# A change to a kernel

A Trainium2 kernel in raw Bass. Each change is traced through the code before it is run; then its result is given, and at the end why.

## The inputs

From the reference program:

~~~python
kernel_name = 'mk_xattn_ffn_d4_seqx_r8_9af2fc'
~~~

The reference program's inputs, by name, type and shape:

~~~text
x: float32 [16, 256, 128]
ctx_512: float32 [16, 1601, 64]
L0_xattn_Wk: float32 [128, 128]
L0_xattn_bk: float32 [128]
L0_xattn_Wq: float32 [128, 128]
L0_xattn_bq: float32 [128]
L0_xattn_Wv: float32 [128, 128]
L0_xattn_bv: float32 [128]
L0_xattn_Wck: float32 [64, 128]
L0_xattn_bck: float32 [128]
L0_xattn_Wcq: float32 [128, 128]
L0_xattn_bcq: float32 [128]
L0_xattn_Wcv: float32 [64, 128]
L0_xattn_bcv: float32 [128]
L0_xattn_Wp: float32 [128, 128]
L0_xattn_bp: float32 [128]
L0_ffn_hasher_w: float32 [32, 128]
L0_ffn_keys: float32 [32, 32]
L0_ffn_values_down: float32 [32, 128, 32]
L0_ffn_values_up: float32 [32, 32, 128]
L0_ffn_scale: float32 [1]
L1_xattn_Wq: float32 [128, 128]
L1_xattn_Wkv: float32 [256, 64]
L1_xattn_Wo: float32 [128, 128]
L1_ffn_w1: float32 [512, 128]
L1_ffn_conv_w: float32 [512, 1, 3]
L1_ffn_conv_b: float32 [512]
L1_ffn_w2: float32 [128, 512]
L2_xattn_ln1_g: float32 [128]
L2_xattn_ln1_b: float32 [128]
L2_xattn_ln2_g: float32 [128]
L2_xattn_ln2_b: float32 [128]
L2_xattn_a1_wq: float32 [16, 128, 32]
L2_xattn_a1_wk: float32 [16, 128, 32]
L2_xattn_a1_wv: float32 [16, 128, 32]
L2_xattn_a1_li1_w: float32 [512, 128]
L2_xattn_a1_li1_b: float32 [128]
L2_xattn_a1_lnx_g: float32 [128]
L2_xattn_a1_lnx_b: float32 [128]
L2_xattn_a1_lny_g: float32 [128]
L2_xattn_a1_lny_b: float32 [128]
L2_xattn_a1_ln3_g: float32 [128]
L2_xattn_a1_ln3_b: float32 [128]
L2_xattn_a1_li2_w: float32 [128, 512]
L2_xattn_a1_li2_b: float32 [512]
L2_xattn_a1_li3_w: float32 [512, 128]
L2_xattn_a1_li3_b: float32 [128]
L2_xattn_a2_wq: float32 [16, 128, 32]
L2_xattn_a2_wk: float32 [16, 64, 32]
L2_xattn_a2_wv: float32 [16, 64, 32]
L2_xattn_a2_li1_w: float32 [512, 128]
L2_xattn_a2_li1_b: float32 [128]
L2_xattn_a2_lnx_g: float32 [128]
L2_xattn_a2_lnx_b: float32 [128]
L2_xattn_a2_lny_g: float32 [64]
L2_xattn_a2_lny_b: float32 [64]
L2_xattn_a2_ln3_g: float32 [128]
L2_xattn_a2_ln3_b: float32 [128]
L2_xattn_a2_li2_w: float32 [128, 512]
L2_xattn_a2_li2_b: float32 [512]
L2_xattn_a2_li3_w: float32 [512, 128]
L2_xattn_a2_li3_b: float32 [128]
L2_ffn_Wg: float32 [8, 128]
L2_ffn_ln_scale: float32 [8, 128]
L2_ffn_ln_bias: float32 [8, 128]
L2_ffn_W1: float32 [8, 128, 32]
L2_ffn_b1: float32 [8, 32]
L2_ffn_W2: float32 [8, 32, 128]
L2_ffn_b2: float32 [8, 128]
L3_xattn_Wq: float32 [128, 128]
L3_xattn_bq: float32 [128]
L3_xattn_Wk: float32 [64, 128]
L3_xattn_bk: float32 [128]
L3_xattn_Wv: float32 [64, 128]
L3_xattn_bv: float32 [128]
L3_xattn_Wo: float32 [128, 128]
L3_xattn_bo: float32 [128]
L3_ffn_Wg: float32 [16, 128]
L3_ffn_We_gate: float32 [16, 64, 128]
L3_ffn_We_up: float32 [16, 64, 128]
L3_ffn_We_down: float32 [16, 128, 64]
L3_ffn_Ws_gate: float32 [256, 128]
L3_ffn_Ws_up: float32 [256, 128]
L3_ffn_Ws_down: float32 [128, 256]
L3_ffn_Wsg: float32 [1, 128]
~~~

## The kernel

This version passes the check below. Parts that the changes do not touch are left out, as marked.

~~~python
from contextlib import ExitStack
import concourse.bass as bass
from concourse import mybir
F32 = mybir.dt.float32
BF16 = mybir.dt.bfloat16
U32 = mybir.dt.uint32
ALU = mybir.AluOpType
ACT = mybir.ActivationFunctionType
AX = mybir.AxisListType
P = 128
BATCH, TOK, C, CC, NKEY = 16, 256, 128, 64, 1601
HEADS = 16
QUADS = HEADS // 4
QT = TOK // P
FTOK = 512
FT = FTOK // P
FSTEPS = BATCH * TOK // FTOK
# ... lines 18 to 29 left out
class Sems:
    def __init__(self, nc, ctx, stage, names):
        self.work = {n: ctx.enter_context(nc.semaphore(f"{stage}_{n}")) for n in names + ["iter_done"]}
        self.go = {e: ctx.enter_context(nc.semaphore(f"{stage}_go_{e}")) for e in ("pe", "act", "dve", "pool")}
    def __getitem__(self, name):
        return self.work[name]
    def end_iteration(self, eng, who):
        eng.drain().then_inc(self["iter_done"], 1)
        eng.wait_ge(self.go[who], 1)
        eng.sem_clear(self.go[who])
    def next_iteration(self, sp):
        sp.wait_ge(self["iter_done"], 4)
        nums = sorted(s.num for s in self.work.values())
        if nums[-1] - nums[0] + 1 == len(nums):
            sp.sem_clear(range(nums[0], nums[-1] + 1))
        else:
            for s in self.work.values():
                sp.sem_clear(s)
        for s in self.go.values():
            sp.sem_inc(s, 1)
class Chain:
    def __init__(self, eng, sem):
        self.eng, self.sem, self.n = eng, sem, 0
    def __call__(self, ins):
        ins.then_inc(self.sem, 1)
        self.n += 1
        self.eng.wait_ge(self.sem, self.n)
class Mem:
    def __init__(self, nc, ctx, stage):
        self.nc, self.ctx, self.stage = nc, ctx, stage
    def __call__(self, name, shape, dt=F32):
        return self.ctx.enter_context(self.nc.sbuf_tensor(f"{self.stage}_{name}", shape, dt))
def load_weights(nc, ctx, stage, pairs, prepare=None):
# ... lines 63 to 76 left out
def ln_stats(dve, S, L, tiles, rows=None):
    for t, x in enumerate(tiles):
        ins = dve.bn_stats(L.st[0:x.shape[0], t, :], x)
    L.chain(ins)
    for t, x in enumerate(tiles):
        ins = dve.bn_aggr(L.mv[0:x.shape[0], t, :], L.st[0:x.shape[0], t, :])
    ins.then_inc(S["ln_var"], 1)
    L.count += 1
    dve.wait_ge(S["ln_rstd"], L.count)
def ln_apply(dve, L, t, out, x):
    n = x.shape[0]
    return dve.tensor_scalar(out, x, L.mv[0:n, t, 0:1], L.rs[0:n, t, 0:1], ALU.subtract, ALU.mult)
def ln_rstd(pool, S, L, k, nt):
    pool.wait_ge(S["ln_var"], k + 1)
    pool.tensor_scalar(L.ve[:, 0:nt, :], L.mv[:, 0:nt, 1:2], EPS, None, ALU.add).then_inc(S["ln_eps"], 1)
    pool.wait_ge(S["ln_eps"], k + 1)
    pool.tensor_tensor(L.rs[:, 0:nt, :], L.ve[:, 0:nt, :], L.mh[:, 0:nt, :], ALU.pow).then_inc(S["ln_rstd"], 1)
LN_SEMS = ["ln_var", "ln_eps", "ln_rstd"]
# ... lines 95 to 97 left out
        self.st = sb("ln_st", [P, n, 6])
        self.mv = sb("ln_mv", [P, n, 2])
# ... lines 100 to 105 left out
    def begin(self, chain):
        self.chain, self.count = chain, 0
# ... lines 108 to 110 left out
        self.tiles, self.chunks = key_tiles(nk), key_chunks(nk)
# ... lines 112 to 119 left out
        self.S4, self.bank, self.ident = G.S4, G.bank, G.ident
# ... lines 121 to 136 left out
    steps = [(s, g, t) for s in sources for g in range(QUADS) for t in range(s.T)]
    end = len(steps)
    at, units_at = {}, {}
# ... lines 140 to 191 left out
    plan = []
    for n in range(max([end - 1] * with_core + [LAG8 - 1] + list(at) + list(units_at)) + 1):
        units = units_at.get(n, [])
# ... lines 195 to 253 left out
        j, rest = k // 2 % 2, k // 4
        return rest % QT, j, k % 2, rest // QT
def attention8(nc, G, stage, x_in, x_out, w, with_self):
# ... lines 257 to 267 left out
    with ExitStack() as ctx:
        sb = Mem(nc, ctx, stage)
# ... lines 270 to 273 left out
        x_res, res = sb("x_res", [P, QT, C]), sb("res", [P, QT, C])
# ... lines 275 to 286 left out
        L = LnMem(sb, QT)
# ... lines 288 to 291 left out
        W_sb = {n: sb(n, list(w[n].shape)) for n in names_w + names_b}
        by_dim = sb("by_dim", [P, P])
        turned = {n: sb(f"{n}_by_dim", list(w[n].shape)) for n in names_w if n[0:2] in ("wq", "wk")}
# ... lines 295 to 299 left out
        S = Sems(nc, ctx, stage, ["x_in", "ctx_in", "ahead_in", "x_res_in", "ln_done", "side_ps", "side_done", "part0", "left",
                                  "part1", "part2", "parts_out", "stacked_first", "stacked_rest", "max_in0", "max_in1", "max_scores0", "max_scores1",
                                  "max_taken", "max_rows", "scores0", "scores1", "probs", "masked", "pv", "heads_out",
                                  "x_out", "dve_own"] + LN_SEMS)
# ... lines 304 to 312 left out
        load_weights(nc, ctx, stage, [(W_sb[n][...], w[n]) for n in names_w + names_b], prepare)
        s_bias = ctx.enter_context(nc.semaphore(f"{stage}_bias"))
# ... lines 315 to 546 left out
        def seg_dve(dve, plan, n_turns, p, prev, cur, nxt, ahead):
            chain = Chain(dve, S["dve_own"])
            for e in plan:
                if e.kind == "unit":
                    qt, j, a, c = e.s.unit8(e.k)
                    bank = max_bank[e.u % 3]
# ... lines 553 to 645 left out
        with nc.Block() as block:
            @block.sync
            def _(sp):
                batches(sp, seg_sync)
            @block.tensor
            def _(pe):
                batches(pe, seg_pe)
            @block.scalar
            def _(act):
                batches(act, seg_act)
            @block.vector
            def _(dve):
                batches(dve, seg_dve)
            @block.gpsimd
            def _(pool):
# ... lines 661 to 679 left out
def schedule32(s, with_tail, with_core, with_next, with_ahead):
    steps = [(g, j) for g in range(QUADS) for j in range(len(s.pairs))]
    n_steps, per_quad = len(steps), len(s.pairs)
    at, units_at = {}, {}
    def put(i, slot, kind, **k):
        at.setdefault((i, slot), []).append(Ev(kind, **k))
    def prepare(i, slot, nxt, kind, **k):
        ahead = i < 0
        if with_next if nxt or ahead else with_core:
            i += n_steps * ahead
            where, key = (units_at, i) if kind == "unit" else (at, (i, slot))
# ... lines 691 to 707 left out
    else:
# ... lines 709 to 718 left out
        for quad in range(1, QUADS + 1):
# ... lines 720 to 723 left out
            slots = [i for i, n in ((-1, 5), (0, 5), (2, 5), (3, 5), (4, 4), (5, 4)) for _ in range(n)]
# ... lines 725 to 730 left out
    plan = []
    last = max([n_steps - 1] * with_core + [LAG32 - 1] * with_tail + [i for i, _ in at] + list(units_at))
    for i in range(last + 1):
        units, k = units_at.get(i, []), i - LAG32
# ... lines 735 to 797 left out
def heads32(nc, G, stage, x_in, x1_out, x_out, w, own):
    nk, cy = (TOK, C) if own else (NKEY, CC)
    s = Source32(nk, own)
    T = s.T
# ... lines 802 to 804 left out
    with ExitStack() as ctx:
        sb = Mem(nc, ctx, stage)
        x_sb = [sb(f"x{p}", [P, QT, C]) for p in range(2)]
        x_res, res = sb("x_res", [P, QT, C]), sb("res", [P, QT, C])
# ... lines 809 to 828 left out
        ones, ones_b = sb("ones", [P, D32]), sb("ones_b", [P, P], BF16)
        names_w = ["wq", "b_out", "lnx_g", "lnx_b"] + ["ln1_g", "ln1_b"] * own
        names_y = ["wk", "wv", "lny_g", "lny_b"]
        W_sb = {n: sb(n, list(w[n].shape)) for n in names_w}
        W_sb.update({n: sb(n, [P] + list(w[n].shape)[1:]) for n in names_y})
        w_out = sb("w_out", [P, QUADS, C])
        L = LnMem(sb, QT if own else T + QT)
# ... lines 836 to 839 left out
        S = Sems(nc, ctx, stage, ["x_in", "ctx_in", "ahead_in", "x_res_in", "x1", "x1_out", "ln_stats", "ln_done", "side_ps",
                                  "side_done", "cast", "max_scores0", "max_scores1", "max_taken", "max_rows", "scores0",
                                  "scores1", "scores2", "scores3", "probs", "added", "kept", "sums", "heads_out", "normed",
                                  "x_out", "dve_own", "ln_minus", "ln_shift"] + LN_SEMS)
# ... lines 844 to 855 left out
        load_weights(nc, ctx, stage, [(W_sb[n][...], w[n]) for n in names_w] + w_rows, prepare)
# ... lines 857 to 902 left out
        def seg_pe(pe, plan, p, prev, cur, nxt, ahead, then):
            for e in plan:
                if e.kind == "unit":
                    h, qt, c = s.unit32(e.k)
                    bank = max_bank[e.u % 2]
# ... lines 908 to 959 left out
                if e.kind == "sums":
# ... lines 961 to 964 left out
                    for h in range(4):
                        both = added[0:n, e.i % ADDS32, h, :] if t1 - t0 == 2 else probs[0:n, e.i % BUFS32, h, 0, :]
# ... lines 967 to 1027 left out
        def seg_act(act, plan, p, prev, cur, nxt, ahead, then):
            for e in plan:
# ... lines 1030 to 1051 left out
                if e.kind in SIDE32 and e.kind != "proj" and not (own and e.kind in ("turn", "v")):
# ... lines 1053 to 1066 left out
                    if e.kind == "ctx":
                        pairs = s.pairs[4 * e.j:4 * e.j + 4]
                        n = sum(t1 - t0 == 2 for t0, t1 in pairs) * P
                        ins = act.activation(yT[p][:, 4 * P * e.j:4 * P * e.j + n], side_bank[:, 0:n], ACT.Identity,
                                             bias=W_sb["lny_b"][:, 0:1], scale=W_sb["lny_g"][:, 0:1])
# ... lines 1072 to 1083 left out
        def seg_dve(dve, plan, p, prev, cur, nxt, ahead, then):
# ... lines 1085 to 1094 left out
            def apply(n, outs, xs):
# ... lines 1096 to 1099 left out
            for e in plan:
                if e.kind == "unit":
                    h, qt, c = s.unit32(e.k)
                    n, bank = s.chunks[c][1], max_bank[e.u % 2]
# ... lines 1104 to 1219 left out
        with nc.Block() as block:
            @block.sync
            def _(sp):
                batches(sp, seg_sync)
            @block.tensor
            def _(pe):
                batches(pe, seg_pe)
            @block.scalar
            def _(act):
                batches(act, seg_act)
            @block.vector
            def _(dve):
                batches(dve, seg_dve)
            @block.gpsimd
            def _(pool):
                batches(pool, seg_pool)
def token_tiles(x):
    return x.rearrange("b t c -> (b t) c").rearrange("(s t p) c -> s p t c", t=FT, p=P)
# ... lines 1238 to 1240 left out
def flat(t):
    return t.rearrange("p t c -> p (t c)")
def transpose_tiles(pe, bank, tiles, ident):
    for t, tile in enumerate(tiles):
        ins = pe.transpose(bank[0:tile.shape[1], t * P:(t + 1) * P], tile, ident[:, :])
    return ins
def mlp32(nc, G, stage, xo_in, skip_in, add_in, out, w, last_ln):
    KH = w["li2_w"].shape[1] // P
    with ExitStack() as ctx:
        sb = Mem(nc, ctx, stage)
        banks = Banks(G).all
        names_w = ["li2_w", "li2_b", "li3_w", "li3_b", "ln3_g", "ln3_b"] + ["ln2_g", "ln2_b"] * last_ln
        W_sb = {n: sb(n, list(w[n].shape)) for n in names_w}
        xo, skip, add, xn = (sb(n, [P, FT, C]) for n in ("xo", "skip", "add", "xn"))
        nT = sb("nT", [C, FTOK])
        hT = sb("hT", [P, KH, FTOK])
        L = LnMem(sb, FT)
        S = Sems(nc, ctx, stage, ["xo_in", "skip_in", "add_in", "xn", "xnT_ps", "nT", "h_ps", "h", "y_ps", "res",
                                  "x_out", "dve_own"] + LN_SEMS)
        load_weights(nc, ctx, stage, [(W_sb[n][...], w[n]) for n in names_w], L.prepare)
        with nc.Block() as block:
            @block.sync
            def _(sp):
# ... lines 1264 to 1269 left out
                    sp.dma_start(token_tiles(out)[i], xn[:, :, :]).then_inc(S["x_out"], 16)
# ... lines 1271 to 1273 left out
            def _(pe):
# ... lines 1275 to 1289 left out
            def _(act):
                with act.Fori(0, FSTEPS) as i:
# ... lines 1292 to 1294 left out
                    for k in range(KH):
                        act.wait_ge(S["h_ps"], k + 1)
                        act.activation(hT[:, k, :], banks[k], ACT.Gelu,
                                       bias=W_sb["li2_b"][:, k:k + 1]).then_inc(S["h"], 1)
                    S.end_iteration(act, "act")
            @block.vector
            def _(dve):
# ... lines 1302 to 1319 left out
                        dve.tensor_tensor(flat(xn[:, :, :]), flat(skip[:, :, :]), banks[5], ALU.add).then_inc(S["res"], 1)
# ... lines 1321 to 1334 left out
            def _(pool):
# ... lines 1336 to 1349 left out
def expert_plan(kind, nh):
    slots = {}
# ... lines 1352 to 1362 left out
        for pos, event in EXPERT_EVENTS[kind]:
            slots.setdefault(i * nh + pos, []).append((event, i, 0))
    return [e for n in sorted(slots) for e in slots[n]]
def experts(nc, G, stage, x_in, out, w, kind):
    K_TOP = {"hash": 4, "top1": 1, "shared": 2}[kind]
    E = {"hash": 32, "top1": 8, "shared": 16}[kind]
    EG = E + (kind == "shared")
    NH = w["w_down"].shape[1]
    top1 = kind == "top1"
    PARTS = 1 if top1 else 3
    TURNS = 3
    with ExitStack() as ctx:
        sb = Mem(nc, ctx, stage)
        banks = Banks(G).all
        names_w = {"hash": ["hasher", "keys", "scale"], "top1": ["gate", "ln_scale", "ln_bias", "b1", "b2"],
                   "shared": ["gate", "w_gate"]}[kind] + ["w_up", "w_down", "iota"]
        W_sb = {n: sb(n, list(w[n].shape)) for n in names_w}
        spread = sb("spread", [PARTS * EG, NH * P])
        spread_g = spread if top1 else sb("spread_b", [PARTS * EG, NH * P], BF16)
        ident_b = sb("ident_b", [P, P], BF16)
        x = [sb(f"x{j}", [P, FT, C]) for j in range(4)]
        res = [sb(f"res{j}", [P, FT, C]) for j in range(2)]
        z = [sb(f"z{j}", [P, FT, C]) for j in range(2)]
        xh = [sb(f"xh{j}", [P, FT, C]) for j in range(2)] if top1 else None
        zT = [sb(f"zT{j}", [C, FTOK]) for j in range(TURNS)]
# ... lines 1388 to 1395 left out
        gates, rest = sb("gates", [P, FT, EG]), sb("rest", [P, FT, EG])
# ... lines 1397 to 1400 left out
        L = LnMem(sb, FT)
        S = Sems(nc, ctx, stage, ["x_in0", "x_in1", "x_in2", "x_in3", "z", "xh", "xz", "zT_ps", "zT", "xhT_ps", "xhT", "hash_ps",
                                  "hash", "logits_ps", "logits", "best", "weight", "gates", "parts", "gT_ps", "gT", "up_ps",
                                  "act", "h", "down", "res", "x_out0", "x_out1", "dve_own", "pool_own"] + LN_SEMS)
# ... lines 1405 to 1407 left out
        load_weights(nc, ctx, stage, [(W_sb[n][...], w[n]) for n in names_w]
                     + [(spread[j * EG:(j + 1) * EG, :], w["spread"]) for j in range(PARTS)], prepare)
        if top1:
            s_bias = ctx.enter_context(nc.semaphore(f"{stage}_bias"))
            HID = NH * P // E
            with nc.Block() as block:
                @block.tensor
                def _(pe):
# ... lines 1416 to 1422 left out
                def _(dve):
# ... lines 1424 to 1426 left out
                    for e in range(E):
                        w1 = W_sb["w_up"][:, e * HID:(e + 1) * HID]
                        dve.tensor_scalar(w1, w1, W_sb["ln_scale"][:, e:e + 1], None, ALU.mult)
        keys = W_sb["keys" if kind == "hash" else "gate"]
        plan = expert_plan(kind, NH)
# ... lines 1432 to 1439 left out
        with nc.Block() as block:
            @block.sync
            def _(sp):
# ... lines 1443 to 1453 left out
            def _(pe):
                for event, i, k in plan:
# ... lines 1456 to 1486 left out
                        transpose_tiles(pe, banks[0], [z[i % 2][:, t, :] for t in range(FT)], G.ident).then_inc(S["zT_ps"], 1)
                    if event == "hash":
                        pe.wait_ge(S["zT"], i + 1)
                        pe.matmul(banks[0][0:32, :], W_sb["hasher"][:, :], zT[i % TURNS][:, :],
                                  start=True, stop=True).then_inc(S["hash_ps"], 1)
                    if event == "logits":
                        if kind == "hash":
                            pe.wait_ge(S["hash"], i + 1)
                        else:
                            pe.wait_ge(S["zT"], i + 1)
# ... lines 1497 to 1501 left out
                    if event == "again_turn":
                        pe.wait_ge(S["xh"], i + 1)
                        pe.wait_ge(S["logits"], i + 1)
                        transpose_tiles(pe, banks[0], [xh[i % 2][:, t, :] for t in range(FT)], G.ident).then_inc(S["xhT_ps"], 1)
                    if event == "gates_turn":
                        pe.wait_ge(S["logits"], i + 1)
                        if top1:
                            pe.wait_ge(S["gates"], i + 1)
                            pe.wait_ge(S["xhT"], i + 1)
                            transpose_tiles(pe, banks[0], [gates[:, t, :] for t in range(FT)], G.ident).then_inc(S["gT_ps"], 1)
# ... lines 1512 to 1519 left out
            def _(act):
                for event, i, k in plan:
# ... lines 1522 to 1531 left out
                    if event in ("turned", "again_turned", "gates_turned") and i >= TURNS:
                        act.wait_ge(S["down"], (i - TURNS) * NH + 1)
                        act.wait_ge(S["up_ps"], (i - TURNS + 1) * NH)
                    if event == "turned":
                        act.wait_ge(S["zT_ps"], i + 1)
                        act.activation(zT[i % TURNS][:, :], banks[0], ACT.Copy).then_inc(S["zT"], 1)
                    if event == "hashed":
                        act.wait_ge(S["hash_ps"], i + 1)
                        act.activation(hashT[:, :], banks[0][0:32, :], ACT.Copy).then_inc(S["hash"], 1)
                    if event == "again_turned":
                        act.wait_ge(S["xhT_ps"], i + 1)
                        act.activation(xhT[i % TURNS][:, :], banks[0], ACT.Copy).then_inc(S["xhT"], 1)
# ... lines 1544 to 1549 left out
                    if event == "gates_turned":
                        act.wait_ge(S["gT_ps"], i + 1)
                        act.activation(gatesT[i % TURNS][:, :], banks[0][0:PARTS * EG, :], ACT.Copy).then_inc(S["gT"], 1)
                S.end_iteration(act, "act")
            @block.vector
            def _(dve):
# ... lines 1556 to 1558 left out
                for event, i, k in plan:
                    kk = i * NH + k
                    if event == "hidden":
                        dve.wait_ge(S["act"], kk + 1)
                        if kk >= 4:
                            dve.wait_ge(S["down"], kk - 3)
# ... lines 1565 to 1567 left out
                        dve.tensor_tensor(hT[:, kk % 4, :], a, tb[1], ALU.mult).then_inc(S["h"], 1)
                    if event == "out":
                        dve.wait_ge(S["down"], (i + 1) * NH)
                        if i >= 2:
                            dve.wait_ge(S[f"x_out{i % 2}"], 16 * (i // 2))
# ... lines 1573 to 1578 left out
                        ins.then_inc(S["res"], 1)
                    if event in ("ln", "ln_again"):
                        if event == "ln":
                            dve.wait_ge(S[f"x_in{i % 4}"], 16 * (i // 4 + 1))
# ... lines 1583 to 1592 left out
                        ins.then_inc(S["ln_var"], 1)
                    if event in ("apply", "apply_again"):
                        dve.wait_ge(S["ln_rstd"], n_ln * i + 1 + (event == "apply_again"))
                        if i >= 2:
                            dve.wait_ge(S["zT_ps" if event == "apply" else "xhT_ps"], i - 1)
                            if event == "apply" and kind == "hash":
                                dve.wait_ge(S["xz"], i - 1)
                        to, src = (z, x[i % 4]) if event == "apply" else (xh, z[i % 2])
                        for t in range(FT):
                            ins = ln_apply(dve, L, t, to[i % 2][:, t, :], src[:, t, :])
                        ins.then_inc(S["z" if event == "apply" else "xh"], 1)
                    if event == "pick":
# ... lines 1605 to 1608 left out
                        dve.tensor_copy(flat(logits[:, :, :]), banks[0][:, 0:FT * EG]).then_inc(S["logits"], 1)
# ... lines 1610 to 1615 left out
                        if not top1:
                            dve.tensor_tensor(shifted[:, :, :], best[:, :, :], best[:, :, 0:1].to_broadcast([P, FT, 8]),
                                              ALU.subtract).then_inc(S["best"], 1)
# ... lines 1619 to 1626 left out
                        else:
                            chain(dve.tensor_tensor(term[:, :, :, :], numbers.to_broadcast([P, FT, K_TOP, E]),
                                                    best_f[:, :, 0:K_TOP, :].to_broadcast([P, FT, K_TOP, E]), ALU.is_equal))
                    if event == "gates":
# ... lines 1631 to 1633 left out
                        chain(dve.tensor_reduce(total[:, :, :], weight[:, :, 0:K_TOP], AX.X, ALU.add))
                        if kind == "shared":
                            chain(dve.tensor_scalar(sig[:, :, :], sig[:, :, :], 1.0, None, ALU.add))
                            dve.reciprocal(gates[:, :, E:EG], sig[:, :, :])
                        chain(dve.reciprocal(inv[:, :, :], total[:, :, :]))
                        chain(dve.tensor_tensor(share[:, :, :, 0], weight[:, :, :], inv[:, :, :].to_broadcast([P, FT, 8]), ALU.mult))
                        chain(dve.tensor_tensor(term[:, :, :, :], term[:, :, :, :],
                                                share[:, :, 0:K_TOP, :].to_broadcast([P, FT, K_TOP, E]), ALU.mult))
                        dve.tensor_reduce(gates[:, :, 0:E], term[:, :, :, :].rearrange("p t k e -> p t e k"), AX.X,
                                          ALU.add).then_inc(S["gates"], 1)
                S.end_iteration(dve, "dve")
            @block.gpsimd
            def _(pool):
                chain = Chain(pool, S["pool_own"])
                for event, i, k in plan:
                    if event in ("ln", "ln_again"):
                        ln_rstd(pool, S, L, n_ln * i + (event == "ln_again"), FT)
                    if event == "apply" and kind == "hash":
                        pool.wait_ge(S["z"], i + 1)
                        pool.tensor_tensor(flat(x[i % 4][:, :, :]), flat(x[i % 4][:, :, :]), flat(z[i % 2][:, :, :]),
                                           ALU.add).then_inc(S["xz"], 1)
                    if event == "parts":
                        pool.wait_ge(S["gates"], i + 1)
                        if i >= 1:
                            pool.wait_ge(S["gT_ps"], i)
                        part = [gate_parts[:, :, j * EG:(j + 1) * EG] for j in range(3)]
                        chain(pool.tensor_copy(part[0], gates[:, :, :]))
                        chain(pool.tensor_tensor(rest[:, :, :], gates[:, :, :], part[0], ALU.subtract))
                        chain(pool.tensor_copy(part[1], rest[:, :, :]))
                        chain(pool.tensor_tensor(rest[:, :, :], rest[:, :, :], part[1], ALU.subtract))
# ... lines 1664 to 1694 stand in the diff
            def _(pe):
# ... lines 1696 to 1701 stand in the diff
                both = [W_sb["w1"][:, :], W_sb["w2"][:, :, :].rearrange("p k c -> p (k c)")]
# ... lines 1703 to 1820 stand in the diff
    x = [d["x"]] + [scratch(f"x_after_{i}") for i in range(7)] + [out]
    own_x1, own_xo, mid_x, cross_xo = (scratch(n) for n in ("own_x1", "own_xo", "mid_x", "cross_xo"))
    attention8(nc, G, "a0", x[0], x[1], sub("a0_"), True)
    experts(nc, G, "f0", x[1], x[2], sub("f0_"), "hash")
    attention8(nc, G, "a1", x[2], x[3], sub("a1_"), False)
    bit_ffn(nc, G, "f1", x[3], x[4], sub("f1_"))
    heads32(nc, G, "own", x[4], own_x1, own_xo, sub("own_"), True)
    mlp32(nc, G, "own_mlp", own_xo, own_x1, None, mid_x, sub("own_"), True)
    heads32(nc, G, "cross", mid_x, None, cross_xo, sub("cross_"), False)
    mlp32(nc, G, "cross_mlp", cross_xo, mid_x, x[4], x[5], sub("cross_"), False)
    experts(nc, G, "f2", x[5], x[6], sub("f2_"), "top1")
    attention8(nc, G, "a3", x[6], x[7], sub("a3_"), False)
    experts(nc, G, "f3", x[7], x[8], sub("f3_"), "shared")
class Globals:
    pass
def program(nc, d, out):
    with ExitStack() as ctx:
        G = Globals()
        G.S4 = ctx.enter_context(nc.psum_tensor("scores_ps", [P, 2, 2, 512], F32))
        G.bank = [ctx.enter_context(nc.psum_tensor(f"bank{i}", [P, 512], F32)) for i in range(4)]
        sb = Mem(nc, ctx, "shared")
        G.ident = sb("ident", [P, P])
        G.spread32 = sb("spread32", [97, 97])
        G.past = sb("past", [P, QT, TOK])
        load_weights(nc, ctx, "shared", [(G.ident[:, :], d["ident"]),
                                         (G.spread32[:, :], d["spread32"]), (G.past[:, :, :], d["past"])])
        G.ctxT, G.ctx = d["ctxT"], d["ctx_512"]
        G.row_of = d["row_of"]
        sub = lambda pre: {k[len(pre):]: v for k, v in d.items() if k.startswith(pre)}
        stages(nc, G, d, sub, out)
def layout(i):
# ... lines 1852 to 1854 left out
    a["ident"] = np.eye(P, dtype=f)
# ... lines 1856 to 1880 left out
    for stage, pre in (("own_", "L2_xattn_a1_"), ("cross_", "L2_xattn_a2_")):
        for m in "qkv":
            a[stage + "w" + m] = i[pre + "w" + m].transpose(1, 0, 2).reshape(i[pre + "w" + m].shape[1], -1)
# ... lines 1884 to 1899 left out
    def down(v):
# ... lines 1901 to 1936 left out
~~~

## The check

Each version is built for the chip and then run in the instruction-level simulator with its race detector on. The run must end, and the outputs must be finite and agree with the reference within bounds. A version can fail by a data race, a semaphore race, a deadlock, NaN or inf, wrong values, a read of memory that it has not written, or a refusal by the build. The simulator fills memory that was never written with NaN and refuses most reads of bytes that still belong to an earlier tile. The race detector takes semaphore waits and drains, with what follows from them, as order. Queue order serves between TensorE's matmuls and transposes, except in the row-tile case below; on another engine it does not order a compute instruction's write after an earlier compute instruction's read, whatever the distance. It also counts as data races, when nothing orders them, two engines on one PSUM bank and 32-partition quadrant, reads included; two matmuls from different row tiles of one tiling mode into one bank and quadrant; and two Pool instructions in which different Q7 cores both read or both write the same 16 partitions, the cores being counted from each operand's start partition. A wait on an engine's compute instruction covers its earlier compute instructions. Most reads of SBUF or PSUM bytes last written under another tensor's name are refused, padding included.

## Change 1, to the kernel above

~~~diff
--- before.py
+++ after.py
@@ -1664,31 +1664,69 @@
                         pool.tensor_copy(part[2], rest[:, :, :]).then_inc(S["parts"], 1)
                 S.end_iteration(pool, "pool")
 ROUND = 1.5 * 2.0 ** 23
+BIT_EVENTS = [(-6, "ln"), (-5, "apply"), (-4, "range"), (-3, "quantise"), (-2, "turn"), (-2, "turned"), (4, "steps"), (10, "out")]
+def bit_plan():
+    slots = {}
+    for i in range(FSTEPS):
+        for t in range(FT):
+            slots.setdefault(i * FT + t, []).append(("conv", i, t))
+    for i in range(FSTEPS):
+        for t in range(FT):
+            slots.setdefault(i * FT + t + 1, []).append(("top", i, t))
+    for i in range(FSTEPS):
+        for pos, event in BIT_EVENTS:
+            slots.setdefault(i * FT + pos, []).append((event, i, 0))
+        for t in range(FT):
+            slots.setdefault(i * FT + 5 + t, []).append(("round", i, t))
+            slots.setdefault(i * FT + 6 + t, []).append(("back", i, t))
+            slots.setdefault(i * FT + 7 + t, []).append(("down", i, t))
+    order = ("conv", "round", "back", "down", "turn", "turned", "top", "ln", "apply", "range", "quantise", "steps", "out")
+    return [e for n in sorted(slots) for e in sorted(slots[n], key=lambda e: order.index(e[0]))]
 def bit_ffn(nc, G, stage, x_in, out, w):
-    KH = w["w1"].shape[1] // P
+    HID = w["w1"].shape[1]
+    KH = HID // P
     NB = FTOK // TOK
+    PER_B = TOK // P
+    AHEAD = 5
     with ExitStack() as ctx:
         sb = Mem(nc, ctx, stage)
         banks = Banks(G).all
         W_sb = {n: sb(n, list(w[n].shape)) for n in ("w1", "w2", "conv_w", "conv_b")}
-        x, z, res = (sb(n, [P, FT, C]) for n in ("x", "z", "res"))
+        x = [sb(f"x{j}", [P, FT, C]) for j in range(AHEAD)]
+        z, res = ([sb(f"{n}{j}", [P, FT, C]) for j in range(2)] for n in ("z", "res"))
         top, unit, per = (sb(n, [P, FT, 1]) for n in ("top", "unit", "per"))
-        zT = sb("zT", [C, FTOK])
-        hp = sb("hp", [P, KH, NB, TOK + 2])
-        cv = sb("cv", [P, KH, NB, TOK])
-        sT = sb("sT", [P, KH, FTOK])
-        s_tok = sb("s_tok", [P, FT, KH * P])
+        s_top, s_unit, s_step = (sb(n, [P, FT, 1]) for n in ("s_top", "s_unit", "s_step"))
+        s_per = [sb(f"s_per{j}", [P, FT, 1]) for j in range(2)]
+        zT = [sb(f"zT{j}", [C, NB, TOK + 2]) for j in range(2)]
+        s = [sb(f"s{j}", [P, FT, HID]) for j in range(2)]
+        q = sb("q", [P, 2, HID], BF16)
+        qT = sb("qT", [P, 2, HID], BF16)
         ones = sb("ones", [P, P])
         wsum, wall, wstep, wper = (sb(n, [P, 2]) for n in ("wsum", "wall", "wstep", "wper"))
+        tap = [sb(f"tap{j}", [C, HID]) for j in range(3)]
+        diag = sb("diag", [P, 3, KH, P])
+        w2_b = sb("w2_b", [P, KH, C], BF16)
+        ident_b = sb("ident_b", [P, P], BF16)
+        bias_rest = sb("bias_rest", [P, KH])
+        bias_parts = sb("bias_parts", [P, KH, 3], BF16)
+        bias_row = sb("bias_row", [3, HID], BF16)
+        ones_b = sb("ones_b", [3, P], BF16)
+        less = sb("less", [P, 1])
         L = LnMem(sb, FT)
-        S = Sems(nc, ctx, stage, ["x_in", "z", "zT_ps", "zT", "h_ps", "hp", "cv", "sT", "st_ps", "s_tok", "sq", "sqT_ps",
-                                  "sqT", "y_ps", "res", "x_out", "dve_own"] + LN_SEMS)
+        S = Sems(nc, ctx, stage, [f"x_in{j}" for j in range(AHEAD)]
+                 + ["z", "zq", "zT_ps", "zT", "cv_ps", "s", "top", "units", "whole", "q", "qT_ps", "qT", "y_ps", "res", "x_out0",
+                    "x_out1", "dve_own"] + LN_SEMS)
         def prepare(pool, chain):
-            chain(pool.memset(hp[:, :, :, :], 0.0))
+            for j in range(2):
+                chain(pool.memset(zT[j][:, :, :], 0.0))
             chain(pool.memset(ones[:, :], 1.0))
+            chain(pool.memset(ones_b[:, :], 1.0))
+            chain(pool.memset(less[:, :], -ROUND))
+            chain(pool.tensor_copy(ident_b[:, :], G.ident[:, :]))
             L.prepare(pool, chain)
         load_weights(nc, ctx, stage, [(W_sb[n][...], w[n]) for n in W_sb], prepare)
-        s_sum, s_all = (ctx.enter_context(nc.semaphore(f"{stage}_{n}")) for n in ("wsum", "wall"))
+        s_sum, s_all, s_diag, s_taps, s_parts, s_bias = (ctx.enter_context(nc.semaphore(f"{stage}_{n}"))
+                                                         for n in ("wsum", "wall", "diag", "taps", "bparts", "bias"))
         s_own = ctx.enter_context(nc.semaphore(f"{stage}_wown"))
         with nc.Block() as block:
             @block.tensor
@@ -1696,6 +1734,17 @@
                 pe.wait_ge(s_sum, 1)
                 pe.sem_clear(s_sum)
                 pe.matmul(banks[0][:, 0:2], ones[:, :], wsum[:, :], start=True, stop=True).then_inc(s_all, 1)
+                pe.wait_ge(s_diag, 1)
+                pe.sem_clear(s_diag)
+                for j in range(3):
+                    for k in range(KH):
+                        ins = pe.matmul(banks[1 + j][:, k * P:(k + 1) * P], ones[:, :], diag[:, j, k, :], start=True, stop=True)
+                ins.then_inc(s_taps, 1)
+                pe.wait_ge(s_parts, 1)
+                pe.sem_clear(s_parts)
+                for k in range(KH):
+                    ins = pe.matmul(banks[4][0:3, k * P:(k + 1) * P], bias_parts[:, k, :], ident_b[:, :], start=True, stop=True)
+                ins.then_inc(s_bias, 1)
             @block.vector
             def _(dve):
                 chain = Chain(dve, s_own)
@@ -1703,118 +1752,190 @@
                 for j, m in enumerate(both):
                     ins = dve.tensor_reduce(wsum[:, j:j + 1], m, AX.X, ALU.add, apply_absolute_value=True)
                 ins.then_inc(s_sum, 1)
+                for j in range(3):
+                    for k in range(KH):
+                        ins = dve.tensor_scalar(diag[:, j, k, :], G.ident[:, :], W_sb["conv_w"][:, k, j:j + 1], None, ALU.mult)
+                ins.then_inc(s_diag, 1)
+                rest = W_sb["conv_b"][:, :]
+                for j in range(3):
+                    chain(dve.tensor_copy(bias_parts[:, :, j], rest))
+                    if j < 2:
+                        chain(dve.tensor_tensor(bias_rest[:, :], rest, bias_parts[:, :, j], ALU.subtract))
+                        rest = bias_rest[:, :]
+                dve.drain().then_inc(s_parts, 1)
                 dve.wait_ge(s_all, 1)
                 dve.sem_clear(s_all)
-                chain(dve.tensor_scalar(wper[:, :], banks[0][:, 0:2], 1.0 / (KH * P * C), 1e-5, ALU.mult, ALU.max))
+                chain(dve.tensor_scalar(wper[:, :], banks[0][:, 0:2], 1.0 / (HID * C), 1e-5, ALU.mult, ALU.max))
                 chain(dve.reciprocal(wstep[:, :], wper[:, :]))
                 for j, m in enumerate(both):
                     chain(dve.tensor_scalar(m, m, wstep[:, j:j + 1], ROUND, ALU.mult, ALU.add))
                     chain(dve.tensor_scalar(m, m, ROUND, 1.0, ALU.subtract, ALU.min))
-                    chain(dve.tensor_scalar(m, m, -1.0, wper[:, j:j + 1], ALU.max, ALU.mult))
+                chain(dve.tensor_scalar(both[0], both[0], -1.0, wper[:, 0:1], ALU.max, ALU.mult))
+                dve.tensor_scalar(w2_b[:, :, :].rearrange("p k c -> p (k c)"), both[1], -1.0, None, ALU.max)
+                dve.wait_ge(s_taps, 1)
+                dve.sem_clear(s_taps)
+                for j in range(3):
+                    dve.tensor_tensor(tap[j][:, :], both[0], banks[1 + j], ALU.mult)
+                dve.wait_ge(s_bias, 1)
+                dve.sem_clear(s_bias)
+                dve.tensor_copy(bias_row[:, :], banks[4][0:3, :])
                 dve.sem_clear(s_own)
-        def quantise(dve, chain, tiles):
-            for t, m in enumerate(tiles):
-                ins = dve.tensor_reduce(top[:, t, :], m, AX.X, ALU.max, apply_absolute_value=True)
-            chain(ins)
-            chain(dve.tensor_scalar(top[:, :, :], top[:, :, :], 1e-5, None, ALU.max))
-            chain(dve.reciprocal(unit[:, :, :], top[:, :, :]))
-            chain(dve.tensor_scalar(unit[:, :, :], unit[:, :, :], 127.0, None, ALU.mult))
-            chain(dve.reciprocal(per[:, :, :], unit[:, :, :]))
-            for t, m in enumerate(tiles):
-                ins = dve.tensor_scalar(m, m, unit[:, t, :], ROUND, ALU.mult, ALU.add)
-            chain(ins)
-            for t, m in enumerate(tiles):
-                ins = dve.tensor_scalar(m, m, ROUND, 127.0, ALU.subtract, ALU.min)
-            chain(ins)
-            for t, m in enumerate(tiles):
-                ins = dve.tensor_scalar(m, m, -128.0, per[:, t, :], ALU.max, ALU.mult)
-            return ins
+        plan = bit_plan()
+        def wide(v):
+            return v[:, :, :].to_broadcast([P, FT, C])
         with nc.Block() as block:
             @block.sync
             def _(sp):
-                with sp.Fori(0, FSTEPS) as i:
-                    sp.dma_start(x[:, :, :], token_tiles(x_in)[i]).then_inc(S["x_in"], 16)
-                    sp.wait_ge(S["res"], 1)
-                    sp.dma_start(token_tiles(out)[i], res[:, :, :]).then_inc(S["x_out"], 16)
-                    sp.wait_ge(S["x_out"], 16)
-                    S.next_iteration(sp)
+                for i in range(AHEAD):
+                    sp.dma_start(x[i][:, :, :], token_tiles(x_in)[i]).then_inc(S[f"x_in{i}"], 16)
+                for i in range(FSTEPS):
+                    sp.wait_ge(S["res"], i + 1)
+                    sp.dma_start(token_tiles(out)[i], res[i % 2][:, :, :]).then_inc(S[f"x_out{i % 2}"], 16)
+                    if i + AHEAD < FSTEPS:
+                        sp.dma_start(x[i % AHEAD][:, :, :], token_tiles(x_in)[i + AHEAD]).then_inc(S[f"x_in{i % AHEAD}"], 16)
+                for j in range(2):
+                    sp.wait_ge(S[f"x_out{j}"], 16 * (FSTEPS // 2))
+                S.next_iteration(sp)
             @block.tensor
             def _(pe):
-                with pe.Fori(0, FSTEPS) as i:
-                    pe.wait_ge(S["z"], 1)
-                    transpose_tiles(pe, banks[4], [z[:, t, :] for t in range(FT)], G.ident).then_inc(S["zT_ps"], 1)
-                    pe.wait_ge(S["zT"], 1)
-                    for k in range(KH):
-                        pe.matmul(banks[k], W_sb["w1"][:, k * P:(k + 1) * P], zT[:, :], start=True, stop=True).then_inc(S["h_ps"], 1)
-                    pe.wait_ge(S["hp"], KH)
-                    pe.wait_ge(S["sT"], KH)
-                    for t in range(FT):
+                for event, i, t in plan:
+                    n = i * FT + t
+                    if event == "turn":
+                        pe.wait_ge(S["zq"], i + 1)
+                        if i >= 1:
+                            pe.wait_ge(S["zT"], i)
+                        transpose_tiles(pe, banks[0], [z[i % 2][:, t, :] for t in range(FT)], G.ident).then_inc(S["zT_ps"], 1)
+                    if event == "conv":
+                        if t == 0:
+                            pe.wait_ge(S["zT"], i + 1)
+                        if n >= 4:
+                            pe.wait_ge(S["s"], n - 3)
+                        bank = banks[2 + n % 4]
+                        pe.matmul(bank, ones_b[:, :], bias_row[:, :], start=True, stop=False)
+                        for j in range(3):
+                            at = t % PER_B * P + j
+                            ins = pe.matmul(bank, zT[i % 2][:, t // PER_B, at:at + P], tap[j][:, :], start=False, stop=(j == 2))
+                        ins.then_inc(S["cv_ps"], 1)
+                    if event == "back":
+                        pe.wait_ge(S["q"], n + 1)
+                        if n >= 2:
+                            pe.wait_ge(S["qT"], n - 1)
                         for k in range(KH):
-                            ins = pe.transpose(banks[t][:, k * P:(k + 1) * P], sT[:, k, t * P:(t + 1) * P], G.ident[:, :])
-                        ins.then_inc(S["st_ps"], 1)
-                    pe.wait_ge(S["sq"], 1)
-                    for k in range(KH):
-                        for t in range(FT):
-                            ins = pe.transpose(banks[4 + k][:, t * P:(t + 1) * P], s_tok[:, t, k * P:(k + 1) * P], G.ident[:, :])
-                        ins.then_inc(S["sqT_ps"], 1)
-                    pe.wait_ge(S["sqT"], KH)
-                    for t in range(FT):
+                            ins = pe.matmul(banks[6 + n % 2][:, k * P:(k + 1) * P], q[:, n % 2, k * P:(k + 1) * P], ident_b[:, :],
+                                            start=True, stop=True)
+                        ins.then_inc(S["qT_ps"], 1)
+                    if event == "down":
+                        pe.wait_ge(S["qT"], n + 1)
+                        if t == 0 and i >= 1:
+                            pe.wait_ge(S["res"], i)
                         for k in range(KH):
-                            ins = pe.matmul(banks[0][:, t * C:(t + 1) * C], sT[:, k, t * P:(t + 1) * P], W_sb["w2"][:, k, :],
+                            ins = pe.matmul(banks[1][:, t * C:(t + 1) * C], qT[:, n % 2, k * P:(k + 1) * P], w2_b[:, k, :],
                                             start=(k == 0), stop=(k == KH - 1))
-                    ins.then_inc(S["y_ps"], 1)
-                    S.end_iteration(pe, "pe")
+                        ins.then_inc(S["y_ps"], 1)
+                S.end_iteration(pe, "pe")
             @block.scalar
             def _(act):
-                with act.Fori(0, FSTEPS) as i:
-                    act.wait_ge(S["zT_ps"], 1)
-                    act.activation(zT[:, :], banks[4], ACT.Copy).then_inc(S["zT"], 1)
-                    for k in range(KH):
-                        act.wait_ge(S["h_ps"], k + 1)
-                        act.activation(hp[:, k, :, 1:TOK + 1], banks[k].rearrange("p (b t) -> p b t", b=NB),
-                                       ACT.Copy).then_inc(S["hp"], 1)
-                    for k in range(KH):
-                        act.wait_ge(S["cv"], k + 1)
-                        act.activation(sT[:, k, :], cv[:, k, :, :].rearrange("p b t -> p (b t)"), ACT.Silu,
-                                       bias=W_sb["conv_b"][:, k:k + 1]).then_inc(S["sT"], 1)
-                    for t in range(FT):
-                        act.wait_ge(S["st_ps"], t + 1)
-                        act.activation(s_tok[:, t, :], banks[t], ACT.Copy).then_inc(S["s_tok"], 1)
-                    for k in range(KH):
-                        act.wait_ge(S["sqT_ps"], k + 1)
-                        act.activation(sT[:, k, :], banks[4 + k], ACT.Copy).then_inc(S["sqT"], 1)
-                    S.end_iteration(act, "act")
+                for event, i, t in plan:
+                    n = i * FT + t
+                    if event == "turned":
+                        act.wait_ge(S["zT_ps"], i + 1)
+                        if i >= 2:
+                            act.wait_ge(S["cv_ps"], (i - 1) * FT)
+                        act.activation(zT[i % 2][:, :, 1:TOK + 1], banks[0].rearrange("p (b t) -> p b t", b=NB),
+                                       ACT.Copy).then_inc(S["zT"], 1)
+                    if event == "conv":
+                        act.wait_ge(S["cv_ps"], n + 1)
+                        if n >= 2 * FT:
+                            act.wait_ge(S["q"], n - 2 * FT + 1)
+                        act.activation(s[i % 2][:, t, :], banks[2 + n % 4], ACT.Silu).then_inc(S["s"], 1)
+                    if event == "round":
+                        act.wait_ge(S["whole"], n + 1)
+                        if n >= 2:
+                            act.wait_ge(S["qT_ps"], n - 1)
+                        act.activation(q[:, n % 2, :], s[i % 2][:, t, :], ACT.Identity, bias=less[:, 0:1]).then_inc(S["q"], 1)
+                    if event == "back":
+                        act.wait_ge(S["qT_ps"], n + 1)
+                        if n >= 2:
+                            act.wait_ge(S["y_ps"], n - 1)
+                        act.activation(qT[:, n % 2, :], banks[6 + n % 2], ACT.Copy).then_inc(S["qT"], 1)
+                S.end_iteration(act, "act")
             @block.vector
             def _(dve):
-                with dve.Fori(0, FSTEPS) as i:
-                    chain = Chain(dve, S["dve_own"])
-                    L.begin(chain)
-                    dve.wait_ge(S["x_in"], 16)
-                    ln_stats(dve, S, L, [x[:, t, :] for t in range(FT)])
-                    for t in range(FT):
-                        ins = ln_apply(dve, L, t, z[:, t, :], x[:, t, :])
-                    chain(ins)
-                    quantise(dve, chain, [z[:, t, :] for t in range(FT)]).then_inc(S["z"], 1)
-                    for k in range(KH):
-                        dve.wait_ge(S["hp"], k + 1)
-                        chain(dve.tensor_scalar(cv[:, k, :, :], hp[:, k, :, 0:TOK], W_sb["conv_w"][:, k, 0:1], None, ALU.mult))
-                        for j in (1, 2):
-                            ins = dve.scalar_tensor_tensor(out=cv[:, k, :, :], in0=hp[:, k, :, j:j + TOK],
-                                                           scalar=W_sb["conv_w"][:, k, j:j + 1], in1=cv[:, k, :, :],
+                chain = Chain(dve, S["dve_own"])
+                for event, i, t in plan:
+                    n = i * FT + t
+                    if event == "ln":
+                        dve.wait_ge(S[f"x_in{i % AHEAD}"], 16 * (i // AHEAD + 1))
+                        if i >= 1:
+                            dve.wait_ge(S["z"], i)
+                        for t in range(FT):
+                            ins = dve.bn_stats(L.st[:, t, :], x[i % AHEAD][:, t, :])
+                        chain(ins)
+                        for t in range(FT):
+                            ins = dve.bn_aggr(L.mv[:, t, :], L.st[:, t, :])
+                        ins.then_inc(S["ln_var"], 1)
+                    if event == "apply":
+                        dve.wait_ge(S["ln_rstd"], i + 1)
+                        if i >= 2:
+                            dve.wait_ge(S["zT_ps"], i - 1)
+                        for t in range(FT):
+                            ins = ln_apply(dve, L, t, z[i % 2][:, t, :], x[i % AHEAD][:, t, :])
+                        ins.then_inc(S["z"], 1)
+                    if event == "range":
+                        dve.wait_ge(S["z"], i + 1)
+                        if i >= 1:
+                            dve.wait_ge(S["zq"], i)
+                        chain(dve.tensor_reduce(top[:, :, 0], z[i % 2][:, :, :], AX.X, ALU.max, apply_absolute_value=True))
+                        chain(dve.tensor_scalar(top[:, :, :], top[:, :, :], 1e-5, None, ALU.max))
+                        chain(dve.reciprocal(unit[:, :, :], top[:, :, :]))
+                        chain(dve.tensor_scalar(unit[:, :, :], unit[:, :, :], 127.0, None, ALU.mult))
+                        chain(dve.reciprocal(per[:, :, :], unit[:, :, :]))
+                    if event == "quantise":
+                        m = z[i % 2][:, :, :]
+                        chain(dve.tensor_tensor(m, m, wide(unit), ALU.mult))
+                        chain(dve.tensor_scalar(m, m, ROUND, None, ALU.add))
+                        chain(dve.tensor_scalar(m, m, ROUND, 127.0, ALU.subtract, ALU.min))
+                        for t in range(FT):
+                            ins = dve.tensor_scalar(z[i % 2][:, t, :], z[i % 2][:, t, :], -128.0, per[:, t, :], ALU.max, ALU.mult)
+                        ins.then_inc(S["zq"], 1)
+                    if event == "top":
+                        dve.wait_ge(S["s"], n + 1)
+                        if t == 0 and i >= 1:
+                            dve.wait_ge(S["units"], i)
+                        dve.tensor_reduce(s_top[:, t, :], s[i % 2][:, t, :], AX.X, ALU.max,
+                                          apply_absolute_value=True).then_inc(S["top"], 1)
+                    if event == "steps":
+                        dve.wait_ge(S["top"], (i + 1) * FT)
+                        if i >= 1:
+                            dve.wait_ge(S["whole"], i * FT)
+                        if i >= 2:
+                            dve.wait_ge(S["res"], i - 1)
+                        chain(dve.tensor_scalar(s_top[:, :, :], s_top[:, :, :], 1e-5, None, ALU.max))
+                        chain(dve.reciprocal(s_unit[:, :, :], s_top[:, :, :]))
+                        chain(dve.tensor_scalar(s_unit[:, :, :], s_unit[:, :, :], 127.0, None, ALU.mult))
+                        chain(dve.reciprocal(s_step[:, :, :], s_unit[:, :, :]))
+                        dve.tensor_scalar(s_per[i % 2][:, :, :], s_step[:, :, :], wper[:, 1:2], None, ALU.mult).then_inc(S["units"], 1)
+                    if event == "round":
+                        m = s[i % 2][:, t, :]
+                        chain(dve.tensor_scalar(m, m, s_unit[:, t, :], 127.0, ALU.mult, ALU.min))
+                        dve.tensor_scalar(m, m, -128.0, ROUND, ALU.max, ALU.add).then_inc(S["whole"], 1)
+                    if event == "out":
+                        dve.wait_ge(S["y_ps"], (i + 1) * FT)
+                        dve.wait_ge(S["units"], i + 1)
+                        if i >= 2:
+                            dve.wait_ge(S[f"x_out{i % 2}"], 16 * (i // 2))
+                        for t in range(FT):
+                            ins = dve.scalar_tensor_tensor(out=res[i % 2][:, t, :], in0=banks[1][:, t * C:(t + 1) * C],
+                                                           scalar=s_per[i % 2][:, t, :], in1=x[i % AHEAD][:, t, :],
                                                            op0=ALU.mult, op1=ALU.add)
-                            if j == 1:
-                                chain(ins)
-                        ins.then_inc(S["cv"], 1)
-                    dve.wait_ge(S["s_tok"], FT)
-                    quantise(dve, chain, [s_tok[:, t, :] for t in range(FT)]).then_inc(S["sq"], 1)
-                    dve.wait_ge(S["y_ps"], 1)
-                    dve.tensor_tensor(flat(res[:, :, :]), banks[0], flat(x[:, :, :]), ALU.add).then_inc(S["res"], 1)
-                    S.end_iteration(dve, "dve")
+                        ins.then_inc(S["res"], 1)
+                S.end_iteration(dve, "dve")
             @block.gpsimd
             def _(pool):
-                with pool.Fori(0, FSTEPS) as i:
-                    ln_rstd(pool, S, L, 0, FT)
-                    S.end_iteration(pool, "pool")
+                for event, i, t in plan:
+                    if event == "ln":
+                        ln_rstd(pool, S, L, i, FT)
+                S.end_iteration(pool, "pool")
 def stages(nc, G, d, sub, out):
     def scratch(name):
         return nc.dram_tensor(f"{name}_dram", [BATCH, TOK, C], F32, kind="Internal").ap()
~~~

### Trace

1. Hunks in order.
- `bit_plan` and `BIT_EVENTS` are new. They build one slot-ordered plan over 8 steps (FSTEPS = 4096/512) of 4 tiles.
- The allocations change. `x` has 5 buffers, while `z`, `res`, `s_per`, `zT` and `s` have 2 each. `q` and `qT` are bf16 with two halves. New names include `tap`, `diag`, `w2_b`, `ident_b`, `bias_*`, `ones_b`, `less`.
- `prepare` memsets `zT`, `ones_b`, `less` and copies `ident_b`.
- The setup block gains PE matmuls into banks 1-4, DVE writes of `diag`, `bias_parts`, `tap`, `w2_b`, `bias_row`, and semaphores `s_diag`, `s_taps`, `s_parts`, `s_bias`.
- The main block is unrolled, with counted semaphores in place of one clear per trip.

2. Widths. The old code copied a 512-wide bank into `[P, KH*P]`, so KH = 4 and HID = 512. `bias_row` [3,512] and `tap` [C,512] each fill one bank. The old `banks[4 + k]` shows that eight banks exist. The large tensors are x 10 KiB, z+res 8, s 16, zT 4, q+qT 4, tap 6, diag 6 and w1+w2 4, about 60 KiB in all, far below the usable 208 KiB.

3. Setup, taps. `diag[:, j, k, :]` is ident times a conv_w column. `ones.T @ diag` repeats conv_w for each hidden unit on all rows. PE waits `s_diag` on the last of 12 DVE writes, which covers the earlier ones. It writes banks 1-3, and DVE reads them after `dve.wait_ge(s_taps, 1)`. Bank 0 is read by DVE after `s_all`, and no later setup matmul writes it. Each `tensor_tensor` has one PSUM input, so it is legal.

4. Setup, bias. The parts go copy, subtract, copy, subtract, copy, each through `chain`, then `dve.drain().then_inc(s_parts, 1)`. PE computes `bias_parts[:, k, :].T @ ident_b`, a [3,128] output, into bank 4. The values are already bf16, so the copy to `bias_row` loses nothing. The three parts sum to the fp32 bias.

5. Do `tap`, `w2_b` and `bias_row` reach the next block, having no increment of their own? Nothing in the setup block waits on them. The unchanged top1 code ends a block with an unincremented `dve.tensor_scalar(w1, ...)` whose result later matmuls need, and that version ran under the detector without a race. That is evidence that leaving a `Block` orders engines. The Block code itself is not printed, so a little doubt stays. Each setup semaphore is cleared by its waiter after its only increment.

6. Convolution. `turned` writes columns 1..256 of each batch, and the halo columns 0 and 257 hold the memset zero under the same tensor. For t=3, j=2, `at` = 130, and 130+128 = 258 is exactly the width. Tap j reads token q+j-1, as `hp[..., j:j+TOK]` did. The group opens with a K=3 bf16 matmul at `start=True`, then three fp32 K=128 matmuls at `start=False`. Is this two row tiles of one mode? Both start at row 0, and they differ in size, not position within one mode. Each matmul has matching operand dtypes.

7. Conv bank reuse. Tile n uses bank 2+n%4. PE at n=4 waits s≥1, at n=17 s≥14, and at n=31 s≥28, each being the read of tile n-4. ACT writing `s` at n=8 waits q≥1, the rounding of tile 0 in that buffer; that q followed `whole`, which followed DVE's `top` read.

8. LN side. ln 0 sits at slot -6, apply -5, range -4, quantise -3, turn -2. ln i+1 waits z≥i+1, which follows rstd, so `st`, `mv`, `ve`, `rs` are free. apply 2 waits zT_ps≥1, when transpose 0 has read z[0]. range i waits zq≥i before overwriting `top`, `unit`, `per`. Turn i waits zT≥i before rewriting bank 0. `turned` 2 waits cv_ps≥4, all tiles of step 0, before zT[0] is rewritten.

9. Activation scales. `top` t=0 of step i waits units≥i, so `s_top` is free and `s_step` was read. `steps` waits top≥4(i+1), whole≥4i for `s_unit`, and res≥i-1 for `s_per[i%2]`. In slot 4i+4 the order runs round (tile 4i-1), top (tile 4i+3), steps, so both counts can be met. Round 4i is in slot 4i+5, after the chained write of `s_unit`.

10. Rounding. DVE now clamps, then adds ROUND; clamping at integers before or after rounding gives the same result. ACT adds `less` = -ROUND. The Trainium skill's ScalarE page gives the affine as one fp32 fused multiply-add before the function, so the difference is an exact integer, and -128..127 fits bf16. `w2_b` holds -1, 0, 1, and the scale wper[1] moved into `s_per`. The output is y·s_step·wper + x, equal to the old one up to fp32 rounding.

11. Back and down. Tile n uses bank 6+n%2 and a half of `q` and `qT`. PE back at n=2 waits qT≥1; ACT round waits qT_ps≥1; ACT back waits y_ps≥1. Each names tile 0, the previous owner. Down writes four column ranges of bank 1; `start=True` clears only bits there, and each earlier group is complete. At t=0 it waits res≥i, and DVE reads only after y_ps≥4(i+1). No two engines meet on a bank.

12. Deadlock? Down 4i in slot 4i+7 needs out i-1, in DVE slot 4i+6. That needs down 4i-1, in PE slot 4i+6. DVE before it needs `s` of tile 4i+5 from ACT slot 4i+5. ACT back n needs y_ps≥n-1, from down n-2 in PE slot n+5. ln 5, slot 14, needs the reload after out 0, slot 10; ln 7, slot 22, follows out 2, slot 18. Every wait points to an earlier slot, or earlier in the same slot's order.

13. DMA. x reload i+5 follows res≥i+1, the last reader of that buffer. x_in0 reaches 32, waited by ln 5; x_in3 and x_in4 reach 16. out 2 waits x_out0≥16, so two DMAs never share a count in flight, and the end waits 64 on each. `next_iteration` clears after four drained increments.

14. Legality and order on DVE. Reduction into `top[:, :, 0]` is [P,4] from [P,4,128]. In `out`, PSUM in0, SBUF scalar and SBUF x are allowed, and `s_per` is ordered by `wait_ge(S["units"], i + 1)`. Silu without a bias uses the builder's default, which is not printed.

15. No fault found. The riskiest access is PE's write of bank 1 against DVE's read in `out`; `pe.wait_ge(S["res"], i)` closes it. Remaining doubt lies in the unprinted block exit and in value changes at rounding thresholds. The forecast is a pass.

Verdict before the run: it passes the check (chance of passing: 86 in 100).

### Result

The version passed the check. It also gave the right result on a Trainium2 chip.

## Why change 1 passed

A near version deadlocked:

~~~text
DeadlockException: Deadlock detected!
simulate(): machine quiescent with 21 timeline(s) still parked — deadlock:
  core 0 I-29611: parked on SemWait { wait: SyncWait { sync_type: semaphore, id: 239, ant_name: Some("f1_res"), wait_mode: sem_ge_imm, wait_value: Some(1), wait_reg: None }, receive_overhead_ns: 0 }
  core 0 I-29778: parked on SemWait { wait: SyncWait { sync_type: semaphore, id: 239, ant_name: Some("f1_res"), wait_mode: sem_ge_imm, wait_value: Some(1), wait_reg: None }, receive_overhead_ns: 29 }
[cut]
~~~

From that version to this one:

~~~diff
--- before.py
+++ after.py
@@ -1688,5 +1688,5 @@
     NB = FTOK // TOK
     PER_B = TOK // P
-    AHEAD = 4
+    AHEAD = 5
     with ExitStack() as ctx:
         sb = Mem(nc, ctx, stage)
~~~

The point that decides between the two versions is the reuse of the `x` buffers. `sync` reloads `x[i % AHEAD]` only after `sp.wait_ge(S["res"], i + 1)`, and `res` is incremented by DVE's `out`. DVE's `ln` waits for that reload through `dve.wait_ge(S[f"x_in{i % AHEAD}"], 16 * (i // AHEAD + 1))`.

In `BIT_EVENTS`, `ln` of step i sits in slot 4i-6 and `out` in slot 4i+10. Within a slot, `order` places `ln` before `out`. With `AHEAD = 5` the first reload is needed by `ln` 5 in slot 14, and it depends on `out` 0 in slot 10, already earlier in DVE's program.

With `AHEAD = 4`, `ln` 4 falls in slot 10, ahead of `out` 0. It waits for `x_in0` at 32, the reload waits for `res` at 1, and `out` 0 stands behind `ln` 4. The message fits: I-29611 and I-29778 are both parked on `f1_res` at 1. They are likely `sync`'s wait and PE's `pe.wait_ge(S["res"], i)` before `down` of step 1. DVE's own parked wait is not in the shown part.

The rule comes from the code: each engine runs its plan in order, so a wait must not depend on that engine's later work.

The trace in hindsight. Step 12 decided it: "ln 5, slot 14, needs the reload after out 0, slot 10" is the exact margin that the near version loses, though step 15 named bank 1 as the riskiest access. Step 5 has one false statement, "Each setup semaphore is cleared by its waiter after its only increment": `s_own` gets 12 increments through `Chain` (5 for the bias parts, 7 for the weights) before its clear. It is harmless, since DVE waits for each one. Step 5 also inferred the ordering at block exit from code that is not printed, and step 14 left Silu's default bias open. The passing run settles both for this kernel in the simulator, and the right result on the chip agrees. The remaining recounts of waits, slots and sizes hold.

To carry over. When a loop becomes a slot-ordered plan with prefetched buffers, and the load's wait and the last reader that frees the buffer are on one engine's timeline, the freeing event must come first, including the order inside a shared slot.
